# A change to a kernel

A Trainium2 kernel in raw Bass. Each change is traced through the code before it is run; then its result is given, and at the end why.

## The inputs

From the reference program:

~~~python
kernel_name = 'mk_lm_tower_d1_tok_ids1024_r4_9ceb83'
~~~

The reference program's inputs, by name, type and shape:

~~~text
x: int32 [8, 512]
L0_tok_W: float32 [50257, 256]
L0_tok_lora_A: float32 [8, 50257]
L0_tok_lora_B: float32 [256, 8]
L0_attn_W_Q: float32 [16, 256, 1]
L0_attn_W_K: float32 [16, 256, 1]
L0_attn_W_V: float32 [16, 256, 64]
L0_attn_W_O: float32 [256, 64, 16]
L0_ffn_W: float32 [256, 256]
L0_ffn_b: float32 [256]
L0_ffn_lora_down: float32 [4, 100]
L0_ffn_lora_up: float32 [50, 4]
L0_ffn_down_aux: float32 [100, 256]
L0_ffn_up_aux: float32 [256, 50]
~~~

## The kernel

This version passes the check below. Parts that the changes do not touch are left out, as marked.

~~~python
from contextlib import ExitStack
import concourse.bass as bass
from concourse import mybir
F32 = mybir.dt.float32
F32R = mybir.dt.float32r
I32 = mybir.dt.int32
ALU = mybir.AluOpType
ACT = mybir.ActivationFunctionType
P = 128
BATCHES = 8
C = 4
T = C * P
D = 256
KD = D // P
H = 16
E = 64
HE = H * E
PAIRS = HE // P
G = 4
HG = H // G
FEAT = 2
R = 8
COPIES = 4
QKV = HE + 2 * H
THIRD = QKV // 3
VLAST = HE - 2 * THIRD
# ... lines 27 to 33 left out
C_LO_K, C_LO_Q, C_HEAD, C_HALFPI = 3 * P, 3 * P + 1, 3 * P + 2, 3 * P + 2 + HG
C_EPS, C_POWER = C_HALFPI + 1, C_HALFPI + 2
N_CONST = C_POWER + 1
class Batch:
    def __init__(self, fixed, reg=None):
        self.fixed, self.reg = fixed, reg
        self.parity = fixed % 2
    def __add__(self, n):
        return Batch(self.fixed + n, self.reg)
    def times(self, n, k=0):
        v = self.fixed * n + k
        return v if self.reg is None else self.reg * (2 * n) + v
def done(b, per, k):
    return b.times(per, k)
# ... lines 48 to 50 left out
def tower(nc, idx, table, wqkv, wo, wff, ld_t, lu_t, da, ua_t, lb_t, bias, consts, out):
    with ExitStack() as ctx:
# ... lines 53 to 56 left out
        cst = sb("cst", [P, N_CONST])
# ... lines 58 to 62 left out
        wqkv_hi, wqkv_lo = (sb(f"wqkv_{n}", [P, KD, QKV], F32R) for n in ("hi", "lo"))
# ... lines 64 to 70 left out
        h1 = sb("h1", [P, 2, C, D])
        h2 = sb("h2", [P, C, D])
        y1, y2 = sb("y1", [P, C, D]), sb("y2", [P, C, D])
        y1_hi, y1_lo = (sb(f"y1_{n}", [P, KD, T], F32R) for n in ("hi", "lo"))
        y2_hi, y2_lo = (sb(f"y2_{n}", [P, KD, T], F32R) for n in ("hi", "lo"))
        ln = [sb(f"ln{i}", [P, C, 6]) for i in (1, 2)]
        ln_mv = [sb(f"ln_mv{i}", [P, C, 2]) for i in (1, 2)]
        ln_ve = [sb(f"ln_ve{i}", [P, C]) for i in (1, 2)]
        ln_rstd = [sb(f"ln_rstd{i}", [P, C]) for i in (1, 2)]
        V = sb("V", [P, C, HE])
        th = sb("th", [P, C, 2 * H])
# ... lines 82 to 91 left out
        wts = sb("wts", [P, 2, H, P])
        st_mask = sb("st_mask", [P, HG, E])
        st_hi = sb("st_hi", [P, HG * E], F32R)
        st = sb("st", [P, HG * E], F32R)
        at_hi, at_lo = (sb(f"at_{n}", [P, PAIRS, C, P], F32R) for n in ("hi", "lo"))
        outb = sb("outb", [P, 2, C, D])
        raw_qkv = V[:, :, :].rearrange("p c n -> p (c n)")[:, 0:KD * QKV].rearrange("p (k n) -> p k n", k=KD)
        raw = wts[:, :, :, :].rearrange("p a h t -> p (a h t)")
        raw_wo = raw[:, 0:PAIRS * D].rearrange("p (k n) -> p k n", k=PAIRS)
        raw_ff = raw[:, PAIRS * D:(PAIRS + KD) * D].rearrange("p (k n) -> p k n", k=KD)
        small = h2[:, :, :]
        raw_da, raw_ua, raw_lb, low2 = (small[:, i, :] for i in range(4))
# ... lines 104 to 112 stand in the diff
        s_cst, s_idx, s_wqkv, s_wo, s_small = (sem(n) for n in ("cst_loaded", "idx_loaded", "wqkv_loaded", "wo_loaded", "small_loaded"))
        s_zero, s_low, s_whi, s_wdone, s_lb2, s_lbhi = (
            sem(n) for n in ("zeros_ready", "low_rank_mm", "w_hi_ready", "w_ready", "lb2_ready", "lb_hi_ready"))
        s_lowc, s_wff, s_lbs = sem("low_rank_copied"), sem("wff_whole"), sem("lb_stack_ready")
        s_idxc = sem("idx_copied")
        s_gather = [sem(f"gathered{i}") for i in range(2)]
        s_arep, s_atp, s_ahi, s_ast, s_lora, s_h1 = (
            sem(n) for n in ("a_rep_ready", "a_turned", "a_hi_ready", "a_stack_ready", "lora_mm", "h1_ready"))
        s_stats = [sem(f"ln{i}_stats") for i in (1, 2)]
        s_mv = [sem(f"ln{i}_mean_var") for i in (1, 2)]
        s_ve = [sem(f"ln{i}_var_eps") for i in (1, 2)]
        s_rstd = [sem(f"ln{i}_rstd") for i in (1, 2)]
        s_y = [sem(f"y{i}_ready") for i in (1, 2)]
        s_ytp = [sem(f"y{i}_turned") for i in (1, 2)]
        s_yhi = [sem(f"y{i}_hi_ready") for i in (1, 2)]
        s_ylo = [sem(f"y{i}_lo_ready") for i in (1, 2)]
        s_vmm, s_vev, s_fk, s_fq, s_cumk = (
            sem(n) for n in ("qkv_mm", "qkv_copied", "k_features", "q_features", "k_sums_mm"))
        s_krep, s_prod, s_den, s_rden, s_fqn, s_qrep = (
            sem(n) for n in ("k_rep_ready", "den_products", "den_ready", "rden_ready", "fqn_ready", "q_rep_ready"))
        s_ktp, s_khi, s_kmix, s_kgrp = (sem(n) for n in ("k_turned", "k_hi_ready", "k_mix_ready", "k_group_ready"))
        s_qtp, s_qhi, s_qmix, s_qhead, s_qgrp = (
            sem(n) for n in ("q_turned", "q_hi_ready", "q_mix_ready", "q_head_ready", "q_group_ready"))
        s_wmm, s_wts, s_at = sem("weights_mm"), sem("weights_masked"), sem("attention_mm")
        s_stmm, s_stm, s_sthi, s_st = (
            sem(n) for n in ("state_mm", "state_masked", "state_hi_ready", "state_ready"))
        s_athi, s_atlo = sem("at_hi_ready"), sem("at_lo_ready")
        s_omm, s_h2, s_h2b, s_ffmm, s_out = (
# ... lines 141 to 150 left out
        def _(sp):
# ... lines 152 to 158 left out
            for dst, src in ((raw_da, da), (raw_ua, ua_t), (raw_ld, ld_t), (raw_lu, lu_t)):
                sp.dma_start(dst[0:src.shape[0], 0:src.shape[1]], src).then_inc(s_small, 16)
# ... lines 161 to 164 left out
            def store(b):
                sp.wait_ge(s_out, done(b, 2, 2))
                rows = out[bass.ds(b.times(T), T), :].rearrange("(c p) n -> p c n", p=P)
                sp.dma_start(rows, outb[:, b.parity, :, :]).then_inc(s_stored[b.parity], 16)
# ... lines 169 to 173 left out
            for i in range(2):
                sp.wait_ge(s_stored[i], 16 * (BATCHES // 2 + 1))
        @block.gpsimd
        def _(pool):
            def gather(b, fresh=False):
                if not fresh:
                    pool.wait_ge(s_h1, done(b + -2, 2, 2))
                nc.gpsimd.tensor_copy(idx_cur[:, b.parity, :], idx_sb[:, bass.ds(b.times(C), C)]).then_inc(s_idxc, 1)
                pool.wait_ge(s_idxc, done(b, 1, 1))
                nc.gpsimd.tensor_tensor(idx_seen[:, :], idx_cur[:, b.parity, :], idx_cur[:, b.parity, :], ALU.add)
                for c in range(C):
                    pool.indirect_dma_start(
                        out=emb[:, b.parity, c, :], out_offset=None, in_=table,
                        in_offset=bass.IndirectOffsetOnAxis(ap=idx_cur[:, b.parity, c:c + 1], axis=0),
                    ).then_inc(s_gather[b.parity], 16)
            def add_bias(b):
                pool.wait_ge(s_h2, done(b, 2, 2))
                pool.wait_ge(s_stored[b.parity], done_parity(b, 16, 16))
# ... lines 192 to 223 stand in the diff
                return nc.tensor.matmul(*args, skip_group_check=True, **kw)
            def split_mm(dst, lhs, rhs, slabs):
                n = 0
                for k in range(slabs):
                    for x, w in ((0, 0), (1, 0), (0, 1)):
                        last = mm(dst, lhs(x, k), rhs(w, k), start=(n == 0), stop=(n == 3 * slabs - 1))
                        n += 1
                return last
            def low_rank():
                pe.wait_ge(s_small, 16 * SMALL_LOADS)
                mm(misc[0:4, 0:D], raw_ld[0:100, 0:4], raw_da[0:100, :], start=True, stop=True).then_inc(s_low, 1)
                pe.wait_ge(s_lowc, 1)
                mm(misc[0:50, 0:D], raw_lu[0:4, 0:50], low1[0:4, :], start=True, stop=True).then_inc(s_low, 1)
# ... lines 237 to 241 left out
            def turn(src):
                for c in range(C):
                    last = nc.tensor.transpose(misc[:, c * P:(c + 1) * P], src(c), ident)
                return last
            def turn_a(b):
# ... lines 247 to 256 stand in the diff
                last.then_inc(s_lora, 1)
            def turn_y(which, y, b, pair):
                pe.wait_ge(s_y[which], done(b, 2, pair + 1))
                for i in range(2):
                    for k in range(KD):
                        j = k * 2 + i
# ... lines 263 to 287 stand in the diff
                    last.then_inc(s_omm, 1)
            def k_sums(b):
                pe.wait_ge(s_fk, done(b, 1, 1))
                mm(misc[:, 0:C * H * FEAT], causal, fk[:, :, :].rearrange("p c n -> p (c n)"), start=True, stop=False)
                n = H * FEAT
                for c in range(C - 1):
                    later = C - 1 - c
                    last = mm(misc[:, (c + 1) * n:C * n].rearrange("p (c n) -> p c n", n=n), ones,
                              fk[:, c, :].unsqueeze(1).to_broadcast([P, later, n]), start=False, stop=(c == C - 2))
# ... lines 297 to 303 stand in the diff
                turn(lambda c: q_rep[:, c, :]).then_inc(s_qtp, 1)
            def weights(b, c, g):
                n = c * G + g
                if n == 0:
                    pe.wait_ge(s_kgrp, done(b, 1, 1))
                    pe.wait_ge(s_qhead, done(b, 1, 1))
                if n >= 2:
                    pe.wait_ge(s_wts, done(b, C * G, n - 1))
# ... lines 312 to 329 stand in the diff
                    pe.wait_ge(s_stm, done(b, C - 1, c))
                for g in range(G):
                    last = mm(state_ps[32 * g:32 * (g + 1), :], k_rep[:, c, 32 * g:32 * (g + 1)],
                              V[:, c, g * HG * E:(g + 1) * HG * E], start=(c == 0), stop=True,
                              tile_position=(0, 32 * g))
                last.then_inc(s_stmm, 1)
            def attend(b, c, g):
                pe.wait_ge(s_wts, done(b, C * G, c * G + g + 1))
# ... lines 338 to 408 stand in the diff
                    heads_free(b, c, first)
                    if c > 0:
# ... lines 411 to 453 stand in the diff
                                         bias=cst[:, C_HALFPI:C_HALFPI + 1])
                    nc.scalar.activation(pairs[:, :, :, 1], th[:, :, o:o + H], ACT.Sin,
                                         scale=QUARTER_PI).then_inc(ready, 1)
            def hi_of_misc(turned, ready, mixed_before):
                act.wait_ge(*turned)
                if mixed_before is not None:
                    act.wait_ge(*mixed_before)
                copy(round_hi[:, :], misc).then_inc(ready, 1)
            def k_groups(b):
                act.wait_ge(s_kmix, done(b, 1, 1))
# ... lines 464 to 467 left out
            def q_groups(b):
                act.wait_ge(s_qmix, done(b, 1, 1))
# ... lines 470 to 473 left out
            def y_hi(which, hi, b, pair):
                act.wait_ge(s_ytp[which], done(b, 2, pair + 1))
                copy(hi[:, :, 2 * pair * P:2 * (pair + 1) * P], misc.rearrange("p (k t) -> p k t", k=KD))\
                    .then_inc(s_yhi[which], 1)
            def state_hi(b, c):
                act.wait_ge(s_stm, done(b, C - 1, c + 1))
# ... lines 480 to 486 stand in the diff
            copy(wqkv_hi[:, :, :], raw_qkv).then_inc(s_whi, 1)
            act.wait_ge(s_wo, 16)
            copy(wo_hi[:, :, :], raw_wo).then_inc(s_whi, 1)
            act.wait_ge(s_low, 1)
            copy(low1[0:4, :], misc[0:4, 0:D]).then_inc(s_lowc, 1)
            act.wait_ge(s_low, 2)
            copy(low2[0:50, :], misc[0:50, 0:D]).then_inc(s_lowc, 1)
            act.wait_ge(s_lb2, 1)
            copy(round_hi[:, 0:D], lb2).then_inc(s_lbhi, 1)
# ... lines 496 to 526 stand in the diff
            y_hi(1, y2_hi, e, 1)
        @block.vector
        def _(dve):
            tt = nc.vector.tensor_tensor
            def stack(dst, hi, whole, lo_rows):
# ... lines 532 to 539 stand in the diff
            def a_to_stack(b):
                dve.wait_ge(s_ahi, done(b, 1, 1))
                stack(a_stack[:, :], round_hi[:, :], misc, lo_k).then_inc(s_ast, 1)
            def add_lora(b, pair):
# ... lines 544 to 568 stand in the diff
                tt(lo[:, :, t], misc.rearrange("p (k t) -> p k t", k=KD), hi[:, :, t].bitcast(F32),
                   ALU.subtract).then_inc(s_ylo[which], 1)
            def k_copies(b):
                dve.wait_ge(s_fk, done(b, 1, 1))
                nc.vector.tensor_copy(
                    k_rep[:, :, :].rearrange("p c (g n x) -> p (c g) n x", g=G, n=COPIES),
                    fk[:, :, :].rearrange("p c (g x) -> p (c g) x", g=G).unsqueeze(2)
                    .to_broadcast([P, C * G, COPIES, HG * FEAT])).then_inc(s_krep, 1)
            def q_over_den(b):
# ... lines 578 to 580 left out
                tt(flat(prod), flat(fq), misc[:, 0:C * H * FEAT], ALU.mult).then_inc(s_prod, 1)
                dve.wait_ge(s_prod, done(b, 1, 1))
# ... lines 583 to 588 left out
                tt(flat(fqn).rearrange("p (n f) -> p n f", f=FEAT), flat(fq).rearrange("p (n f) -> p n f", f=FEAT),
                   rden[:, :].unsqueeze(2).to_broadcast([P, C * H, FEAT]), ALU.mult).then_inc(s_fqn, 1)
                dve.wait_ge(s_fqn, done(b, 1, 1))
                nc.vector.tensor_copy(
                    q_rep[:, :, :].rearrange("p c (g n x) -> p (c g) n x", g=G, n=COPIES),
                    fqn[:, :, :].rearrange("p c (g x) -> p (c g) x", g=G).unsqueeze(2)
                    .to_broadcast([P, C * G, COPIES, HG * FEAT])).then_inc(s_qrep, 1)
            def k_to_mix(b, first):
                dve.wait_ge(s_khi, done(b, 1, 1))
                if not first:
                    dve.wait_ge(s_kgrp, done(b + -1, 1, 1))
                stack(k_mix[:, :], round_hi[:, :], misc, lo_k).then_inc(s_kmix, 1)
            def q_to_mix(b, first):
                dve.wait_ge(s_qhi, done(b, 1, 1))
                if not first:
                    dve.wait_ge(s_qgrp, done(b + -1, 1, 1))
                stack(q_mix[:, :], round_hi[:, :], misc, lo_q).then_inc(s_qmix, 1)
            def q_heads(b):
                dve.wait_ge(s_qmix, done(b, 1, 1))
                for h in range(HG):
                    last = nc.vector.tensor_scalar(q_head[:, h, :], q_mix[:, :], cst[:, C_HEAD + h:C_HEAD + h + 1],
                                                   None, ALU.mult)
# ... lines 611 to 618 stand in the diff
                n = c * G + g
                dve.wait_ge(s_wmm, done(b, C * G, n + 1))
                if c >= 2:
                    dve.wait_ge(s_at, done(b, C * G, n - 2 * G + 1))
                tt(wts[:, c % 2, g * HG:(g + 1) * HG, :], ps[:, 5 + n % 2, :].rearrange("p (h t) -> p h t", t=P),
                   causal.unsqueeze(1).to_broadcast([P, HG, P]), ALU.mult).then_inc(s_wts, 1)
            def mask_state(b, c):
                dve.wait_ge(s_stmm, done(b, C - 1, c + 1))
                tt(st_mask[:, :, :], state_ps.rearrange("p (h e) -> p h e", e=E),
                   cst[:, C_HEAD:C_HEAD + HG].unsqueeze(2).to_broadcast([P, HG, E]), ALU.mult).then_inc(s_stm, 1)
            def state_to_stack(b, c):
                dve.wait_ge(s_sthi, done(b, C - 1, c + 1))
# ... lines 631 to 637 stand in the diff
                if pair == 0:
                    dve.wait_ge(s_h2b, done(b, 1, 1))
                o = outb[:, b.parity, 2 * pair:2 * pair + 2, :]
                tt(o, o, misc_pair, ALU.add).then_inc(s_out, 1)
            nc.vector.memset(h2[:, :, :], 0.0).then_inc(s_zero, 1)
# ... lines 643 to 645 left out
            b0 = Batch(0)
# ... lines 647 to 650 left out
            tt(raw_ff, raw_ff, misc_pair, ALU.add).then_inc(s_wff, 1)
            dve.wait_ge(s_lbhi, 1)
            stack(lb_stack[:, :], round_hi[:, 0:D], lb2, lo_q).then_inc(s_lbs, 1)
            for n, (lo, whole, hi) in enumerate(((wqkv_lo, raw_qkv, wqkv_hi), (wo_lo, raw_wo, wo_hi),
                                                 (wff_lo, raw_ff, wff_hi))):
                dve.wait_ge(s_whi, n + 1)
                tt(lo[:, :, :], whole, hi[:, :, :].bitcast(F32), ALU.subtract).then_inc(s_wdone, 1)
            a_copies(b0)
# ... lines 659 to 729 stand in the diff
    row = np.arange(P)
    a[:, C_CAUSAL:C_CAUSAL + P] = row[:, None] <= row[None, :]
    a[:, C_ONES:C_ONES + P] = 1
    a[:, C_IDENT:C_IDENT + P] = np.eye(P)
    copy = row // (HG * FEAT) % COPIES
# ... lines 735 to 742 left out
def kernel(x, L0_tok_W, L0_tok_lora_A, L0_tok_lora_B, L0_attn_W_Q, L0_attn_W_K, L0_attn_W_V, L0_attn_W_O,
# ... lines 744 to 763 left out
    arrays, args = {}, []
    for name, a in layout.items():
        a = np.ascontiguousarray(a)
        arrays[f"in_{name}"] = a
        args.append(nc.dram_tensor(f"in_{name}", a.shape, mybir.dt.from_np(a.dtype), kind="ExternalInput").ap())
    args.append(nc.dram_tensor("out_h", (BATCHES * T, D), F32, kind="ExternalOutput").ap())
# ... lines 770 to 772 left out
~~~

## The check

Each version is built for the chip and then run in the instruction-level simulator with its race detector on. The run must end, and the outputs must be finite and agree with the reference within bounds. A version can fail by a data race, a semaphore race, a deadlock, NaN or inf, wrong values, a read of memory that it has not written, or a refusal by the build. The simulator fills memory that was never written with NaN and refuses most reads of bytes that still belong to an earlier tile.

## Change 1, to the kernel above

~~~diff
--- before.py
+++ after.py
@@ -104,9 +104,10 @@
         small_b = y2[:, :, :]
         raw_ld, raw_lu, low1, lb2 = (small_b[:, i, :] for i in range(4))
         ps = ctx.enter_context(nc.psum_tensor("ps", [P, 8, 512], F32))
-        heads_ps = [ps[:, 0:2, :].rearrange("p a (b t) -> p (a b) t", t=P),
-                    ps[:, 3:5, :].rearrange("p a (b t) -> p (a b) t", t=P)]
-        proj_ps = [ps[:, 3 + i, :].rearrange("p (c n) -> p c n", n=D) for i in range(2)]
+        heads_ps = ps[:, 0:2, :].rearrange("p a (b t) -> p (a b) t", t=P)
+        proj_ps = [ps[:, 4 - i, :].rearrange("p (c n) -> p c n", n=D) for i in range(2)]
+        def third_ps(c, j):
+            return ps[:, 3 + (1 + 3 * c + j) % 2, 0:THIRD]
         state_ps = ps[:, 2, 0:HG * E]
         misc = ps[:, 7, :]
         misc_pair = misc.rearrange("p (c n) -> p c n", n=D)
@@ -192,32 +193,40 @@
                 nc.gpsimd.tensor_tensor(outb[:, b.parity, :, :], h2[:, :, :],
                                         bias_sb[:, :].unsqueeze(1).to_broadcast([P, C, D]),
                                         ALU.add).then_inc(s_h2b, 1)
-            def norm_rstd(which, b):
-                pool.wait_ge(s_mv[which], done(b, 1, 1))
-                cols = [cst[:, i:i + 1].to_broadcast([P, C]) for i in (C_EPS, C_POWER)]
-                nc.gpsimd.tensor_tensor(ln_ve[which][:, :], ln_mv[which][:, :, 1], cols[0],
+            def norm_rstd(which, b, pair):
+                pool.wait_ge(s_mv[which], done(b, 2, pair + 1))
+                c = slice(2 * pair, 2 * pair + 2)
+                cols = [cst[:, i:i + 1].to_broadcast([P, 2]) for i in (C_EPS, C_POWER)]
+                nc.gpsimd.tensor_tensor(ln_ve[which][:, c], ln_mv[which][:, c, 1], cols[0],
                                         ALU.add).then_inc(s_ve[which], 1)
-                pool.wait_ge(s_ve[which], done(b, 1, 1))
-                nc.gpsimd.tensor_tensor(ln_rstd[which][:, :], ln_ve[which][:, :], cols[1],
+                pool.wait_ge(s_ve[which], done(b, 2, pair + 1))
+                nc.gpsimd.tensor_tensor(ln_rstd[which][:, c], ln_ve[which][:, c], cols[1],
                                         ALU.pow).then_inc(s_rstd[which], 1)
             pool.wait_ge(s_idx, 16)
             b0 = Batch(0)
             gather(b0, fresh=True)
             pool.wait_ge(s_small, 16 * SMALL_LOADS)
             pool.wait_ge(s_cst, 16)
-            norm_rstd(0, b0)
+            norm_rstd(0, b0, 0)
+            norm_rstd(0, b0, 1)
             def run(b, first, last):
+                prev, nxt = b + -1, b + 1
                 if not last:
-                    gather(b + 1, fresh=first)
-                if not first:
-                    add_bias(b + -1)
-                    norm_rstd(1, b + -1)
+                    gather(nxt, fresh=first)
+                if not first:
+                    add_bias(prev)
                 if not last:
-                    norm_rstd(0, b + 1)
+                    norm_rstd(0, nxt, 0)
+                if not first:
+                    norm_rstd(1, prev, 0)
+                    norm_rstd(1, prev, 1)
+                if not last:
+                    norm_rstd(0, nxt, 1)
             iterations(pool, run)
             e = Batch(BATCHES - 1)
             add_bias(e)
-            norm_rstd(1, e)
+            norm_rstd(1, e, 0)
+            norm_rstd(1, e, 1)
         @block.tensor
         def _(pe):
             def mm(*args, **kw):
@@ -247,10 +256,7 @@
                 pe.wait_ge(s_arep, done(b, 1, 1))
                 turn(lambda c: a_rep[:, c, :]).then_inc(s_atp, 1)
             def lora(b, pair):
-                if pair == 0:
-                    pe.wait_ge(s_ast, done(b, 1, 1))
-                else:
-                    pe.wait_ge(s_h1, done(b, 2, 1))
+                pe.wait_ge(s_ast, done(b, 1, 1))
                 for i in range(2):
                     t = (2 * pair + i) * P
                     last = mm(misc_pair[:, i, :], a_stack[:, t:t + P], lb_stack[:, :], start=(i == 0), stop=True)
@@ -263,25 +269,27 @@
                         last = nc.tensor.transpose(misc[:, j * P:(j + 1) * P], y[:, 2 * pair + i, k * P:(k + 1) * P],
                                                    ident)
                 last.then_inc(s_ytp[which], 1)
-            def qkv(b, first):
-                parts = (y1_hi, y1_lo)
-                w = (wqkv_hi, wqkv_lo)
-                for c in range(C):
-                    if c % 2 == 0:
-                        pe.wait_ge(s_ylo[0], done(b, 2, c // 2 + 1))
-                    for j in range(3):
-                        if c > 0:
-                            pe.wait_ge(s_vev, done(b, 3 * C, 3 * (c - 1) + j + 1))
-                        elif not first and j < 2:
-                            pe.wait_ge(s_atlo, done(b + -1, C, 3))
-                        elif not first:
-                            pe.wait_ge(s_stm, done(b + -1, C - 1, C - 1))
-                        split_mm(ps[:, j, 0:THIRD], lambda x, k: parts[x][:, k, c * P:(c + 1) * P],
-                                 lambda x, k: w[x][:, k, j * THIRD:(j + 1) * THIRD], KD).then_inc(s_vmm, 1)
+            def qkv(b, c, j, fresh=None):
+                parts, w = (y1_hi, y1_lo), (wqkv_hi, wqkv_lo)
+                n = 3 * c + j
+                if n in (0, 6):
+                    pe.wait_ge(s_ylo[0], done(b, 2, c // 2 + 1))
+                if n >= 2:
+                    pe.wait_ge(s_vev, done(b, 3 * C, n - 1))
+                elif b.reg is None and b.fixed == 1:
+                    pe.wait_ge(s_vev, done(b + -1, 3 * C, 3 * C - 1 + n))
+                elif b.reg is not None or b.fixed > 0:
+                    pe.wait_ge(s_h2, done(b + -2, 2, n + 1))
+                split_mm(third_ps(c, j), lambda x, k: parts[x][:, k, c * P:(c + 1) * P],
+                         lambda x, k: w[x][:, k, j * THIRD:(j + 1) * THIRD], KD).then_inc(s_vmm, 1)
             def out_proj(b, c):
                 parts, w = (at_hi, at_lo), (wo_hi, wo_lo)
-                if c == 0:
-                    pe.wait_ge(s_atlo, done(b, C, C))
+                pe.wait_ge(s_atlo, done(b, C, c + 1))
+                if c % 2 == 0:
+                    if b.reg is not None or b.fixed < BATCHES - 1:
+                        pe.wait_ge(s_vev, done(b + 1, 3 * C, 3 * C - 1 + c // 2))
+                    else:
+                        pe.wait_ge(s_h2, done(b + -1, 2, c // 2 + 1))
                 last = split_mm(proj_ps[c // 2][:, c % 2, :], lambda x, k: parts[x][:, k, c, :],
                                 lambda x, k: w[x][:, k, :], PAIRS)
                 if c % 2 == 1:
@@ -297,7 +305,6 @@
                 last.then_inc(s_cumk, 1)
             def turn_k(b):
                 pe.wait_ge(s_krep, done(b, 1, 1))
-                pe.wait_ge(s_prod, done(b, 1, 1))
                 turn(lambda c: k_rep[:, c, :]).then_inc(s_ktp, 1)
             def turn_q(b):
                 pe.wait_ge(s_qrep, done(b, 1, 1))
@@ -312,18 +319,16 @@
                 mm(ps[:, 5 + n % 2, :].rearrange("p (h t) -> p h t", t=P), k_group[:, g, c * P:(c + 1) * P],
                    q_head[:, :, c * P:(c + 1) * P], start=True, stop=True).then_inc(s_wmm, 1)
             def heads_free(b, c, first):
-                if c == 0:
-                    pe.wait_ge(s_vev, done(b, 3 * C, 3 * C))
-                elif c == 1 and not first:
-                    pe.wait_ge(s_h2, done(b + -1, 2, 2))
-                elif c >= 2:
-                    pe.wait_ge(s_atlo, done(b, C, c - 1))
+                if c > 0:
+                    pe.wait_ge(s_atlo, done(b, C, c))
+                elif not first:
+                    pe.wait_ge(s_atlo, done(b + -1, C, C))
             def cross(b, c):
                 pe.wait_ge(s_st, done(b, C - 1, c))
                 if c == 1:
                     pe.wait_ge(s_qgrp, done(b, 1, 1))
                 for i in range(PAIRS):
-                    mm(heads_ps[c % 2][:, i, :], st[:, (i % 2) * P:(i % 2 + 1) * P],
+                    mm(heads_ps[:, i, :], st[:, (i % 2) * P:(i % 2 + 1) * P],
                        q_group[:, i // 2, c * P:(c + 1) * P], start=(i % 4 == 0), stop=False)
             def state(b, c):
                 if c > 0:
@@ -338,71 +343,86 @@
                 for h in range(g * HG, (g + 1) * HG):
                     half = slice(64 * (h % 2), 64 * (h % 2) + 64)
                     opens = c == 0 and h % 8 < 2
-                    last = mm(heads_ps[c % 2][half, h // 2, :], V[:, c, h * E:(h + 1) * E], wts[:, c % 2, h, :],
+                    last = mm(heads_ps[half, h // 2, :], V[:, c, h * E:(h + 1) * E], wts[:, c % 2, h, :],
                               start=opens, stop=(h % 8 >= 6))
                 last.then_inc(s_at, 1)
             def ffn(b, pair):
                 parts, w = (y2_hi, y2_lo), (wff_hi, wff_lo)
-                if pair == 0:
-                    pe.wait_ge(s_ylo[1], done(b, 2, 2))
-                else:
-                    pe.wait_ge(s_out, done(b, 2, 1))
+                pe.wait_ge(s_ylo[1], done(b, 2, pair + 1))
                 for i in range(2):
                     t = (2 * pair + i) * P
                     last = split_mm(misc_pair[:, i, :], lambda x, k: parts[x][:, k, t:t + P],
                                     lambda x, k: w[x][:, k, :], KD)
                 last.then_inc(s_ffmm, 1)
+            misc_read = []
+            def with_misc(step, *args, until):
+                if misc_read:
+                    pe.wait_ge(*misc_read.pop())
+                step(*args)
+                misc_read.append(until)
+            def do_turn_a(b):
+                with_misc(turn_a, b, until=(s_ast, done(b, 1, 1)))
+            def do_lora(b, pair):
+                with_misc(lora, b, pair, until=(s_h1, done(b, 2, pair + 1)))
+            def do_turn_y(which, y, b, pair):
+                with_misc(turn_y, which, y, b, pair, until=(s_ylo[which], done(b, 2, pair + 1)))
+            def do_ffn(b, pair):
+                with_misc(ffn, b, pair, until=(s_out, done(b, 2, pair + 1)))
             pe.wait_ge(s_cst, 16)
             low_rank()
+            misc_read.append((s_wff, 1))
+            b0 = Batch(0)
+            do_turn_a(b0)
+            pe.wait_ge(s_lbs, 1)
+            for pair in range(2):
+                do_lora(b0, pair)
+            for pair in range(2):
+                do_turn_y(0, y1, b0, pair)
             pe.wait_ge(s_wdone, 3)
-            b0 = Batch(0)
-            turn_a(b0)
-            lora(b0, 0)
-            lora(b0, 1)
-            pe.wait_ge(s_h1, done(b0, 2, 2))
-            turn_y(0, y1, b0, 0)
-            pe.wait_ge(s_ylo[0], done(b0, 2, 1))
-            turn_y(0, y1, b0, 1)
-            def slot(b, c, second, first, last):
-                if c == 0 and not last:
-                    if not second:
-                        lora(b + 1, 0)
-                    else:
-                        lora(b + 1, 1)
-                if c == 1 and not first:
-                    if not second:
-                        pe.wait_ge(s_h1, done(b + 1, 2, 2)) if not last else pe.wait_ge(s_qmix, done(b, 1, 1))
-                    else:
-                        pe.wait_ge(s_ylo[1], done(b + -1, 2, 1))
-                    turn_y(1, y2, b + -1, int(second))
-                if c == 2 and not first:
-                    ffn(b + -1, int(second))
-                if c == 3 and not last:
-                    if second:
-                        pe.wait_ge(s_ylo[0], done(b + 1, 2, 1))
-                    elif not first:
-                        pe.wait_ge(s_out, done(b + -1, 2, 2))
-                    else:
-                        pe.wait_ge(s_h1, done(b + 1, 2, 2))
-                    turn_y(0, y1, b + 1, int(second))
+            for c in range(C - 1):
+                for j in range(3):
+                    qkv(b0, c, j)
+            def between(b, c, g, first, last):
+                prev, nxt = b + -1, b + 1
+                if not last:
+                    if (c, g) == (0, 1):
+                        do_lora(nxt, 1)
+                    if (c, g) == (0, 3):
+                        do_turn_y(0, y1, nxt, 0)
+                    if c > 0 and g == 1:
+                        qkv(nxt, c - 1, 0)
+                    if (c, g) == (2, 1):
+                        do_turn_y(0, y1, nxt, 1)
+                    if c > 0 and g == 3:
+                        qkv(nxt, c - 1, 1)
+                        qkv(nxt, c - 1, 2)
+                if not first:
+                    if (c, g) == (1, 3):
+                        do_turn_y(1, y2, prev, 0)
+                    if (c, g) == (2, 3):
+                        do_turn_y(1, y2, prev, 1)
+                    if (c, g) == (3, 1):
+                        do_ffn(prev, 0)
+                    if (c, g) == (3, 3):
+                        do_ffn(prev, 1)
             def run(b, first, last):
-                qkv(b, first)
-                if not first:
-                    out_proj(b + -1, 0)
-                    out_proj(b + -1, 1)
-                pe.wait_ge(s_ylo[0], done(b, 2, 2))
-                k_sums(b)
-                if not first:
-                    out_proj(b + -1, 2)
-                turn_k(b)
-                if not first:
-                    out_proj(b + -1, 3)
-                pe.wait_ge(s_kmix, done(b, 1, 1))
+                prev = b + -1
+                for j in range(3):
+                    qkv(b, C - 1, j)
+                if not first:
+                    out_proj(prev, 0)
+                with_misc(k_sums, b, until=(s_prod, done(b, 1, 1)))
+                if not first:
+                    out_proj(prev, 1)
+                with_misc(turn_k, b, until=(s_kmix, done(b, 1, 1)))
+                if not first:
+                    out_proj(prev, 2)
+                with_misc(turn_q, b, until=(s_qmix, done(b, 1, 1)))
+                if not first:
+                    out_proj(prev, 3)
                 if not last:
-                    turn_a(b + 1)
-                    pe.wait_ge(s_ast, done(b + 1, 1, 1))
-                turn_q(b)
-                pe.wait_ge(s_qmix, done(b, 1, 1))
+                    do_turn_a(b + 1)
+                    do_lora(b + 1, 0)
                 weights(b, 0, 0)
                 weights(b, 0, 1)
                 for c in range(C):
@@ -411,43 +431,36 @@
                         cross(b, c)
                     if c < C - 1:
                         state(b, c)
-                    weights(b, c, 2)
-                    attend(b, c, 0)
-                    weights(b, c, 3)
-                    attend(b, c, 1)
-                    slot(b, c, False, first, last)
-                    if c < C - 1:
-                        weights(b, c + 1, 0)
-                    attend(b, c, 2)
-                    if c < C - 1:
-                        weights(b, c + 1, 1)
-                    attend(b, c, 3)
-                    slot(b, c, True, first, last)
+                    for g in range(G):
+                        if g < 2:
+                            weights(b, c, g + 2)
+                        elif c < C - 1:
+                            weights(b, c + 1, g - 2)
+                        attend(b, c, g)
+                        between(b, c, g, first, last)
+                pe.wait_ge(*misc_read.pop())
             iterations(pe, run)
             e = Batch(BATCHES - 1)
             for c in range(C):
                 out_proj(e, c)
-            turn_y(1, y2, e, 0)
-            pe.wait_ge(s_ylo[1], done(e, 2, 1))
-            turn_y(1, y2, e, 1)
-            ffn(e, 0)
-            ffn(e, 1)
+            for pair in range(2):
+                do_turn_y(1, y2, e, pair)
+            for pair in range(2):
+                do_ffn(e, pair)
         @block.scalar
         def _(act):
             def copy(dst, src):
                 return nc.scalar.activation(dst, src, ACT.Copy)
-            def v_copy(b, c):
-                for j in range(3):
-                    act.wait_ge(s_vmm, done(b, 3 * C, 3 * c + j + 1))
-                    if j < 2:
-                        copy(V[:, c, j * THIRD:(j + 1) * THIRD], ps[:, j, 0:THIRD]).then_inc(s_vev, 1)
-                    else:
-                        copy(V[:, c, 2 * THIRD:HE], ps[:, 2, 0:VLAST])
-                        nc.scalar.activation(th[:, c, :], ps[:, 2, VLAST:THIRD], ACT.Tanh).then_inc(s_vev, 1)
+            def v_copy(b, c, j):
+                act.wait_ge(s_vmm, done(b, 3 * C, 3 * c + j + 1))
+                src = third_ps(c, j)
+                if j < 2:
+                    copy(V[:, c, j * THIRD:(j + 1) * THIRD], src).then_inc(s_vev, 1)
+                else:
+                    copy(V[:, c, 2 * THIRD:HE], src[:, 0:VLAST])
+                    nc.scalar.activation(th[:, c, :], src[:, VLAST:THIRD], ACT.Tanh).then_inc(s_vev, 1)
             def features(b):
                 act.wait_ge(s_vev, done(b, 3 * C, 3 * C))
-                if not (b.reg is None and b.fixed == 0):
-                    act.wait_ge(s_qrep, done(b + -1, 1, 1))
                 for f, ready, o in ((fk, s_fk, H), (fq, s_fq, 0)):
                     pairs = f[:, :, :].rearrange("p c (h f) -> p c h f", f=FEAT)
                     nc.scalar.activation(pairs[:, :, :, 0], th[:, :, o:o + H], ACT.Sin, scale=QUARTER_PI,
@@ -480,7 +493,7 @@
                 copy(st_hi[:, :], st_mask[:, :, :].rearrange("p h e -> p (h e)")).then_inc(s_sthi, 1)
             def heads_hi(b, c):
                 act.wait_ge(s_at, done(b, C * G, (c + 1) * G))
-                copy(at_hi[:, :, c, :], heads_ps[c % 2]).then_inc(s_athi, 1)
+                copy(at_hi[:, :, c, :], heads_ps).then_inc(s_athi, 1)
             act.wait_ge(s_cst, 16)
             nc.scalar.activation(rden[:, 0:1], cst[:, 0:1], ACT.Silu)
             act.wait_ge(s_wqkv, 16)
@@ -496,31 +509,38 @@
             act.wait_ge(s_wff, 1)
             copy(wff_hi[:, :, :], raw_ff).then_inc(s_whi, 1)
             b0 = Batch(0)
-            hi_of_misc((s_atp, 1), s_ahi, (s_wdone, 3))
+            hi_of_misc((s_atp, 1), s_ahi, (s_lbs, 1))
             y_hi(0, y1_hi, b0, 0)
             y_hi(0, y1_hi, b0, 1)
+            for c in range(C - 1):
+                for j in range(3):
+                    v_copy(b0, c, j)
             def run(b, first, last):
-                for c in range(C):
-                    v_copy(b, c)
+                prev, nxt = b + -1, b + 1
+                for j in range(3):
+                    v_copy(b, C - 1, j)
                 features(b)
                 hi_of_misc((s_ktp, done(b, 1, 1)), s_khi, (s_ast, done(b, 1, 1)))
                 k_groups(b)
+                hi_of_misc((s_qtp, done(b, 1, 1)), s_qhi, (s_kmix, done(b, 1, 1)))
                 if not last:
-                    hi_of_misc((s_atp, done(b + 1, 1, 1)), s_ahi, (s_kmix, done(b, 1, 1)))
-                hi_of_misc((s_qtp, done(b, 1, 1)), s_qhi, (s_ast, done(b + 1, 1, 1)) if not last else None)
+                    hi_of_misc((s_atp, done(nxt, 1, 1)), s_ahi, (s_qmix, done(b, 1, 1)))
                 q_groups(b)
                 for c in range(C):
                     if c < C - 1:
                         state_hi(b, c)
-                    if c == 1 and not first:
-                        y_hi(1, y2_hi, b + -1, 0)
-                    if c == 3 and not last:
-                        y_hi(0, y1_hi, b + 1, 0)
+                    if c > 0 and not last:
+                        v_copy(nxt, c - 1, 0)
+                    if c == 2 and not last:
+                        y_hi(0, y1_hi, nxt, 1)
                     heads_hi(b, c)
-                    if c == 1 and not first:
-                        y_hi(1, y2_hi, b + -1, 1)
-                    if c == 3 and not last:
-                        y_hi(0, y1_hi, b + 1, 1)
+                    if c == 0 and not last:
+                        y_hi(0, y1_hi, nxt, 0)
+                    if c > 0 and not last:
+                        v_copy(nxt, c - 1, 1)
+                        v_copy(nxt, c - 1, 2)
+                    if c in (1, 2) and not first:
+                        y_hi(1, y2_hi, prev, c - 1)
             iterations(act, run)
             e = Batch(BATCHES - 1)
             y_hi(1, y2_hi, e, 0)
@@ -532,8 +552,6 @@
                 return nc.vector.scalar_tensor_tensor(dst, hi.bitcast(F32), lo_rows, whole, ALU.mult, ALU.add)
             def a_copies(b):
                 dve.wait_ge(s_gather[b.parity], done_parity(b, 16 * C, 16 * C))
-                if not (b.reg is None and b.fixed == 0):
-                    dve.wait_ge(s_atp, done(b + -1, 1, 1))
                 nc.vector.tensor_copy(
                     a_rep[:, :, 0:COPIES * R].rearrange("p c (n r) -> p c n r", r=R),
                     emb[:, b.parity, :, D:ROW].unsqueeze(2).to_broadcast([P, C, COPIES, R])).then_inc(s_arep, 1)
@@ -544,25 +562,23 @@
                 dve.wait_ge(s_lora, done(b, 2, pair + 1))
                 tt(h1[:, b.parity, 2 * pair:2 * pair + 2, :], emb[:, b.parity, 2 * pair:2 * pair + 2, 0:D],
                    misc_pair, ALU.add).then_inc(s_h1, 1)
-            def norm_stats(which, x, ready, b):
+            def norm_stats(which, x, ready, b, pair):
                 dve.wait_ge(*ready)
-                for c in range(C):
+                tiles = range(2 * pair, 2 * pair + 2)
+                for c in tiles:
                     last = nc.vector.bn_stats(ln[which][:, c, :], x[:, c, :])
                 last.then_inc(s_stats[which], 1)
                 dve.wait_ge(s_cst, 16)
-                dve.wait_ge(s_stats[which], done(b, 1, 1))
-                for c in range(C):
+                dve.wait_ge(s_stats[which], done(b, 2, pair + 1))
+                for c in tiles:
                     last = nc.vector.bn_aggr(ln_mv[which][:, c, :], ln[which][:, c, :])
                 last.then_inc(s_mv[which], 1)
-            def norm_apply(which, x, y, b):
-                dve.wait_ge(s_rstd[which], done(b, 1, 1))
-                if not (b.reg is None and b.fixed == 0):
-                    dve.wait_ge(s_ytp[which], done(b + -1, 2, 2))
-                for c in range(C):
+            def norm_apply(which, x, y, b, pair):
+                dve.wait_ge(s_rstd[which], done(b, 2, pair + 1))
+                for c in range(2 * pair, 2 * pair + 2):
                     last = nc.vector.tensor_scalar(y[:, c, :], x[:, c, :], ln_mv[which][:, c, 0:1],
                                                    ln_rstd[which][:, c:c + 1], ALU.subtract, ALU.mult)
-                    if c % 2 == 1:
-                        last.then_inc(s_y[which], 1)
+                last.then_inc(s_y[which], 1)
             def y_lo(which, hi, lo, b, pair):
                 dve.wait_ge(s_yhi[which], done(b, 2, pair + 1))
                 t = slice(2 * pair * P, 2 * (pair + 1) * P)
@@ -611,8 +627,6 @@
                 last.then_inc(s_qhead, 1)
             def add_attention(b, pair):
                 dve.wait_ge(s_omm, done(b, 2, pair + 1))
-                if pair == 0 and not (b.reg is None and b.fixed == 0):
-                    dve.wait_ge(s_h2b, done(b + -1, 1, 1))
                 tt(h2[:, 2 * pair:2 * pair + 2, :], h1[:, b.parity, 2 * pair:2 * pair + 2, :], proj_ps[pair],
                    ALU.add).then_inc(s_h2, 1)
             def mask(b, c, g):
@@ -631,7 +645,7 @@
                 stack(st[:, :], st_hi[:, :], st_mask[:, :, :].rearrange("p h e -> p (h e)"), lo_k).then_inc(s_st, 1)
             def heads_lo(b, c):
                 dve.wait_ge(s_athi, done(b, C, c + 1))
-                tt(at_lo[:, :, c, :], heads_ps[c % 2], at_hi[:, :, c, :].bitcast(F32), ALU.subtract)\
+                tt(at_lo[:, :, c, :], heads_ps, at_hi[:, :, c, :].bitcast(F32), ALU.subtract)\
                     .then_inc(s_atlo, 1)
             def add_ffn(b, pair):
                 dve.wait_ge(s_ffmm, done(b, 2, pair + 1))
@@ -659,71 +673,84 @@
             a_to_stack(b0)
             add_lora(b0, 0)
             add_lora(b0, 1)
-            norm_stats(0, h1[:, 0, :, :], (s_h1, 2), b0)
-            norm_apply(0, h1[:, 0, :, :], y1, b0)
-            y_lo(0, y1_hi, y1_lo, b0, 0)
-            y_lo(0, y1_hi, y1_lo, b0, 1)
+            for pair in range(2):
+                norm_stats(0, h1[:, 0, :, :], (s_h1, pair + 1), b0, pair)
+            for pair in range(2):
+                norm_apply(0, h1[:, 0, :, :], y1, b0, pair)
+            for pair in range(2):
+                y_lo(0, y1_hi, y1_lo, b0, pair)
+            def between(b, c, g, first, last):
+                prev, nxt = b + -1, b + 1
+                if c > 0 and g == 1:
+                    heads_lo(b, c - 1)
+                if c < C - 1 and g == 1:
+                    mask_state(b, c)
+                if c < C - 1 and g == 2:
+                    state_to_stack(b, c)
+                if not last:
+                    x = h1[:, nxt.parity, :, :]
+                    if (c, g) == (0, 1):
+                        norm_stats(0, x, (s_h1, done(nxt, 2, 1)), nxt, 0)
+                    if (c, g) == (0, 3):
+                        add_lora(nxt, 1)
+                        norm_apply(0, x, y1, nxt, 0)
+                    if (c, g) == (1, 1):
+                        y_lo(0, y1_hi, y1_lo, nxt, 0)
+                    if (c, g) == (1, 3):
+                        norm_stats(0, x, (s_h1, done(nxt, 2, 2)), nxt, 1)
+                    if (c, g) == (2, 1):
+                        norm_apply(0, x, y1, nxt, 1)
+                    if (c, g) == (2, 2):
+                        y_lo(0, y1_hi, y1_lo, nxt, 1)
+                if not first:
+                    if (c, g) == (0, 3):
+                        norm_stats(1, h2, (s_h2, done(prev, 2, 1)), prev, 0)
+                    if (c, g) == (1, 2):
+                        norm_stats(1, h2, (s_h2, done(prev, 2, 2)), prev, 1)
+                    if (c, g) == (1, 3):
+                        norm_apply(1, h2, y2, prev, 0)
+                    if (c, g) == (2, 2):
+                        y_lo(1, y2_hi, y2_lo, prev, 0)
+                    if (c, g) == (2, 3):
+                        norm_apply(1, h2, y2, prev, 1)
+                    if (c, g) == (3, 1):
+                        y_lo(1, y2_hi, y2_lo, prev, 1)
+                    if (c, g) == (3, 3):
+                        add_ffn(prev, 0)
             def run(b, first, last):
                 prev, nxt = b + -1, b + 1
+                k_copies(b)
+                q_over_den(b)
+                if not first:
+                    add_attention(prev, 0)
+                k_to_mix(b, first)
+                q_to_mix(b, first)
+                q_heads(b)
+                if not first:
+                    add_attention(prev, 1)
                 if not last:
                     a_copies(nxt)
-                if not first:
-                    add_attention(prev, 0)
-                k_copies(b)
-                q_over_den(b)
-                k_to_mix(b, first)
-                if not last:
                     a_to_stack(nxt)
-                if not first:
-                    add_attention(prev, 1)
-                q_to_mix(b, first)
-                q_heads(b)
+                    add_lora(nxt, 0)
                 for c in range(C):
-                    mask(b, c, 0)
-                    mask(b, c, 1)
-                    if c < C - 1:
-                        mask_state(b, c)
-                    if c > 0:
-                        heads_lo(b, c - 1)
-                    if c == 0 and not first:
-                        norm_stats(1, h2, (s_h2, done(prev, 2, 2)), prev)
-                    if c == 1 and not last:
-                        add_lora(nxt, 1)
-                    if c == 2 and not first:
-                        y_lo(1, y2_hi, y2_lo, prev, 1)
-                    if c == 3 and not first:
-                        add_ffn(prev, 1)
-                    mask(b, c, 2)
-                    if c < C - 1:
-                        state_to_stack(b, c)
-                    mask(b, c, 3)
-                    if c == 0 and not last:
-                        add_lora(nxt, 0)
-                    if c == 0 and not first:
-                        norm_apply(1, h2, y2, prev)
-                    if c == 1 and not first:
-                        y_lo(1, y2_hi, y2_lo, prev, 0)
-                    if c == 1 and not last:
-                        norm_stats(0, h1[:, nxt.parity, :, :], (s_h1, done(nxt, 2, 2)), nxt)
-                    if c == 2 and not first:
-                        add_ffn(prev, 0)
-                    if c == 2 and not last:
-                        norm_apply(0, h1[:, nxt.parity, :, :], y1, nxt)
-                    if c == 3 and not last:
-                        y_lo(0, y1_hi, y1_lo, nxt, 0)
+                    for g in range(G):
+                        mask(b, c, g)
+                        between(b, c, g, first, last)
                 heads_lo(b, C - 1)
-                if not last:
-                    y_lo(0, y1_hi, y1_lo, nxt, 1)
+                if not first:
+                    add_ffn(prev, 1)
             iterations(dve, run)
             e = Batch(BATCHES - 1)
-            add_attention(e, 0)
-            add_attention(e, 1)
-            norm_stats(1, h2, (s_h2, done(e, 2, 2)), e)
-            norm_apply(1, h2, y2, e)
-            y_lo(1, y2_hi, y2_lo, e, 0)
-            y_lo(1, y2_hi, y2_lo, e, 1)
-            add_ffn(e, 0)
-            add_ffn(e, 1)
+            for pair in range(2):
+                add_attention(e, pair)
+            for pair in range(2):
+                norm_stats(1, h2, (s_h2, done(e, 2, pair + 1)), e, pair)
+            for pair in range(2):
+                norm_apply(1, h2, y2, e, pair)
+            for pair in range(2):
+                y_lo(1, y2_hi, y2_lo, e, pair)
+            for pair in range(2):
+                add_ffn(e, pair)
 def constants():
     import numpy as np
     a = np.zeros((P, N_CONST), np.float32)
~~~

### Trace

1. The diff, in order.
 - PSUM map: `heads_ps` becomes one view of banks 0-1; `proj_ps[0]` is bank 4 and `proj_ps[1]` bank 3; `third_ps(c, j)` alternates banks 4 and 3; state stays in bank 2, weights in 5 and 6, misc in 7.
 - Pool: `norm_rstd` works per pair, counts go to 2 per batch, and the order in `run` changes.
 - PE: `qkv(b, c, j)` is issued third by third and spread into the preceding batch's chunks; `out_proj`, `heads_free`, `lora` and `ffn` get new waits; `with_misc` keeps one pending wait for bank 7; `between` replaces `slot`.
 - ACT: `v_copy` per third, waits dropped in `features`, `y_hi` and `hi_of_misc` reordered.
 - DVE: norms per pair, waits dropped in `a_copies`, `norm_apply` and `add_attention`, and a new `between`.

2. Banks 3 and 4. n=3c+j gives bank 4 for even n and bank 3 for odd n. For n≥2, `pe.wait_ge(s_vev, done(b, 3 * C, n - 1))` covers third n-2, the last user of that bank. For batch 1, n=0 waits for 11 (third 10 of batch 0, bank 4) and n=1 for 12 (third 11, bank 3). Later batches wait on `s_h2` of b-2, pair n, whose `add_attention` read that same bank. `out_proj(prev, 0)` waits for `s_vev` 11 of b, and c=2 for 12. Every hand-over of these two banks has a wait.

3. Single `heads_ps`. `heads_free` for c>0 waits `s_atlo` at c, so `heads_lo(b, c-1)` has read it, and that followed `heads_hi`. At c=0 it waits for all four of b-1. Could PE stall there? DVE reaches `heads_lo(b, c-1)` after `mask(b,c,0)` and `mask(b,c,1)`, whose weights were issued in chunk c-1 at g=2 and 3. That wait alone forms no cycle.

4. V has one copy. `v_copy(nxt, c-1, j)` overwrites V[:, c-1] while batch b runs. It waits on `s_vmm` of a matmul issued after `attend(b, c-1, 3)` and `state(b, c-1)`; the Trainium skill states that MATMULs start and complete in program order, so those reads are over. The wait on `s_vev` 12 removed from `heads_free` is implied: `k_sums` waits `s_fk`, and `features` waited for `s_vev` 12.

5. Other removed waits. `s_h2b` in `add_attention`: `add_ffn(prev-1, 0)` already waited for it on DVE. `s_ytp` in `norm_apply`: the preceding batch's `y_lo` followed `y_hi`, which waited for `s_ytp`. `s_qrep` in `features`: ACT has since waited for `s_qtp` of b-1, which follows `s_qrep`. `s_wdone` on round_hi is replaced by `(s_lbs, 1)`, the end of its only reader.

6. Pool order against DVE in a middle batch. Pool serves (0,nxt,0), (1,prev,0), (1,prev,1), (0,nxt,1). DVE gives the statistics at (0,1), (0,3), (1,2), (1,3) and needs the results at (0,3), (1,3), (2,3), (2,1). Each result is needed only after the statistics ahead of it in Pool's queue have been issued, so this closes.

7. Misc in batch 0. `first` is true. The sequence is k_sums, turn_k, turn_q, turn_a(1), lora(1,0), lora(1,1), turn_y(0,y1,1,0), then turn_y(0,y1,1,1) at (2,1). The last waits for `s_ylo[0]` = 3, given by `y_lo(0, ..., 1, 0)` at DVE (1,1). Then DVE (2,1) applies norm pair 1 and (2,2) runs `y_lo(0, ..., 1, 1)`. Batch 0 gets through.

8. Misc in batch 1 (prev=0, nxt=2; neither first nor last). At PE (1,3), after the two thirds, `do_turn_y(1, y2, prev, 0)` runs and leaves the pending wait `(s_ylo[1], done(0,2,1))` = 1. The next misc user is at (2,1): `do_turn_y(0, y1, nxt, 1)`. `with_misc` first executes `pe.wait_ge(*misc_read.pop())`, so PE waits for `s_ylo[1]` ≥ 1.

9. Who raises `s_ylo[1]` to 1? Only `y_lo(1, y2_hi, y2_lo, prev, 0)`, on DVE at (2,2). What stands before it on DVE? In the same `between` call, the `not last` part comes first: `if (c, g) == (2, 2): y_lo(0, y1_hi, y1_lo, nxt, 1)`. It waits `s_yhi[0]` ≥ done(2,2,2) = 6. Only five increments exist by then: two each for batches 0 and 1, and one for pair 0 of batch 2.

10. The sixth comes from ACT chunk 2, `y_hi(0, y1_hi, nxt, 1)`, which waits `s_ytp[0]` ≥ 6. That increment is made by PE's `turn_y(0, y1, 2, 1)`, the transpose held in step 8. The circle is therefore: PE waits for `s_ylo[1]`=1; DVE would give it, but sits one step earlier waiting for `s_yhi[0]`=6; ACT would give that, but waits for `s_ytp[0]`=6; PE would give that.

11. Can another path break it? Does DVE reach (2,2)? `mask(b,2,2)` needs weights n=10, issued on PE at g=0 of chunk 2; `state_to_stack(b,2)` needs `state_hi(2)`, which ACT runs first. Even an earlier stall would not release PE. ACT's `y_hi(1, y2_hi, prev, 0)` at chunk 1 supplies `s_yhi[1]`=1, but DVE is not waiting on that one yet. Each queue executes its waits in order, so no timing avoids the circle. The lines of `iterations` are left out, but eight batches must include one with both a predecessor and a successor.

12. Remaining places. `ffn(prev, 0)` at (3,1) would wait for `s_ylo[1]` of pair 1, given at DVE (3,1), and `ffn(prev, 1)` for `s_out`, given by `add_ffn(prev, 0)` at (3,3). Neither holds a second circle. The tail runs turn, `y_lo`, ffn in one consistent order.

13. Weighing. Bank hand-overs and removed waits all close. The only fault is the crossed order of the two `y_lo` calls at (2,2) against the misc order on PE. It is certain in the first middle batch, before any output of batch 0 is stored. The forecast is a deadlock.

Verdict before the run: it deadlocks (chance of passing: 3 in 100).

### Result

The version deadlocked.

~~~text
DeadlockException: Deadlock detected!
simulate(): machine quiescent with 8 timeline(s) still parked — deadlock:
  Core 0: ACT waits for PE, PE waits for DVE, DVE waits for ACT.
  The program has branches, so an instruction said to be still to come may never run.
  Core 0: ACT is stuck at I-2430 (Activation, kernel.py:453): y1_turned (Sem133) is 5 and must be >= 6. PE I-930 (Matmult, kernel.py:269) adds 1 on each pass of its loop, and PE is stuck in that loop at I-1070; 3 more instructions would add to it.
  Core 0: PE is stuck at I-1070 (EventSemaphore, just before kernel.py:269): y2_lo_ready (Sem138) is 0 and must be >= 1. DVE I-2988 (TensorTensor, kernel.py:585) would add 1, but comes 1 instruction after I-2986, where DVE is stuck; 7 more instructions would add to it.
  Core 0: DVE is stuck at I-2986 (TensorTensor, kernel.py:585): y1_hi_ready (Sem135) is 5 and must be >= 6. ACT I-2393 (Activation, kernel.py:453) adds 1 on each pass of its loop, and ACT is stuck in that loop at I-2430; 3 more instructions would add to it.
  Core 0: SP is stuck at I-3406 (FusedRegOps, just before kernel.py:169): out_ready (Sem172) is 0 and must be >= 2. DVE I-3025 (TensorTensor, kernel.py:655) would add 1, but comes 23 instructions after I-2986, where DVE is stuck; 7 more instructions would add to it.
  Core 0: PL is stuck at I-248 (EventSemaphore, just before kernel.py:193): h2_ready (Sem169) is 2 and must be >= 4. DVE I-2831 (TensorTensor
~~~

## Trying a fix

Steps 8 to 10 found this circle: PE parked on y2_lo_ready 0 of 1, DVE on y1_hi_ready 5 of 6, ACT on y1_turned 5 of 6. A repair must put `y_lo(1, ..., prev, 0)` before `y_lo(0, ..., nxt, 1)` on DVE, matching PE's bank 7 order.

~~~diff
--- before.py
+++ after.py
@@ -710,5 +710,5 @@
                     if (c, g) == (1, 3):
                         norm_apply(1, h2, y2, prev, 0)
-                    if (c, g) == (2, 2):
+                    if (c, g) == (2, 1):
                         y_lo(1, y2_hi, y2_lo, prev, 0)
                     if (c, g) == (2, 3):
~~~

At (2,1) DVE first applies norm pair 1 of nxt, then runs the moved `y_lo`. Its `y_hi` ends ACT's chunk 1 and needs only PE's transpose at (1,3), so PE is released before DVE waits at (2,2). No count changes. The new wait follows `heads_lo` and `mask_state`, so chunk 2's inputs are already given. The remaining risk is a race or second circle in the removed waits or left-out lines; the bank 7 order otherwise agrees through chunk 3. Chance of passing: 87 in 100.

The patched version passed the check.

The pass, in the simulator, confirms the order on DVE and that no second fault showed; the patched version was not run on a chip. It cures the circle with one placement and no extra wait. `mask(b, 2, 2)` now stands behind that `y_lo`, so the forecast's "chunk 2's inputs are already given" is too broad. Its "must" is too strong as well: the circle needs both orders, so changing the order of the two turns on PE, with the calls on ACT to match, is another way to open it (not run). By the code, placing the call inside (2,2), ahead of `y_lo(0, ..., nxt, 1)`, would also open the circle (not run).

## Why change 1 failed

The rule comes from the code: when in-order queues each wait for a step behind another's wait, no timing frees them. Before the change, both y2 turns and both ffn calls came ahead of the y1 turns on PE, and DVE made its `y_lo` and `add_ffn` calls in that same order. A chip would hang too (not run): the Trainium skill page "Debugging Trainium Hangs" lists an unsatisfiable set of semaphore waits as a cause.

The trace in hindsight. The forecast was right. Steps 8 to 10 decided it, and their values match the message. Step 11 rests partly on the left-out `iterations`; the message settles that a middle batch is reached, and out_ready at 0 agrees with step 13's claim that nothing of batch 0 was stored. The pass of the patched version, which differs only in one placement, supports steps 2 to 6 and 12, which closed the other places, for the simulator only.

To carry over. When one PSUM bank is handed round by a pending wait on its last reader, as `with_misc` does here, compare the order of users on the issuing engine with the order of the releasing reads on the engine that makes them, in a batch where every branch is active.
